# A change to a kernel

A Trainium2 kernel in Tile for eight cores. Each change is traced through the code before it is run; then its result is given, and at the end why.

## The inputs

From the reference program:

~~~python
kernel_name = 'mk_adj_preln_d1_adj_r2_ddd8a1'
~~~

The reference program's inputs, by name, type and shape, before any split over the cores:

~~~text
x: bfloat16 [64, 128, 128]
adj: bfloat16 [64, 128, 128]
L0_gnn_w_se: bfloat16 [3, 128]
L0_gnn_b_se: bfloat16 [3]
L0_gnn_conv1_w: bfloat16 [128, 128, 1]
L0_gnn_bn1_g: bfloat16 [128]
L0_gnn_bn1_b: bfloat16 [128]
L0_gnn_bn1_m: bfloat16 [128]
L0_gnn_bn1_v: bfloat16 [128]
L0_gnn_conv2_w: bfloat16 [128, 128, 17]
L0_gnn_bn2_g: bfloat16 [128]
L0_gnn_bn2_b: bfloat16 [128]
L0_gnn_bn2_m: bfloat16 [128]
L0_gnn_bn2_v: bfloat16 [128]
L0_gnn_w_msg: bfloat16 [128, 128]
L0_gnn_b_msg: bfloat16 [128]
L0_gnn_w_ih: bfloat16 [384, 256]
L0_gnn_b_ih: bfloat16 [384]
L0_gnn_w_hh: bfloat16 [384, 128]
L0_gnn_b_hh: bfloat16 [384]
~~~

## The kernel

This version passes the check below.

~~~python
from contextlib import ExitStack
import concourse.bass as bass
import concourse.tile as tile
from concourse import mybir
from concourse.libnrt import PhysicalAddress
from concourse.replica_groups import get_dma_mask_from_physical, logical_to_physical_core_id
from concourse.masks import make_identity
BF = mybir.dt.bfloat16
F32 = mybir.dt.float32
AF = mybir.ActivationFunctionType
OP = mybir.AluOpType
ET = mybir.EngineType
EPS = 1e-5
NCORE = 8
G = 8
CH = 4
def input_shard_spec():
    s = ("core_a", "core_b", "hbm")
    return {"x": (s, None, None), "adj": (s, None, None)}
def kernel(tc, ins, outs):
    nc = tc.nc
    out = outs[0]
    p = "L0_gnn_"
    V, S, P, T = nc.vector, nc.scalar, nc.gpsimd, nc.tensor
    with tc.tile_pool(name="const", bufs=1) as cp, \
         tc.tile_pool(name="work", bufs=1) as wp, \
         tc.tile_pool(name="rot", bufs=5) as rp, \
         tc.tile_pool(name="ps", bufs=8, space=bass.MemoryType.PSUM) as pp, \
         ExitStack() as es:
        def ps(name, tag="ps", bufs=6):
            return pp.tile([128, 512], F32, tag=tag, bufs=bufs, name=name)
        def psb(name, tag="ps", bufs=6):
            return pp.tile([128, 1024], BF, tag=tag, bufs=bufs, name=name)
        wz = cp.tile([128, 512], BF, name="wz")
        epst = cp.tile([128, 1], F32, name="epst")
        junk = cp.tile([128, 2], F32, name="junk")
        V.memset(epst[:], EPS)
        V.memset(wz[:], 0.0)
        x_sb = wp.tile([128, CH, 2, 128], BF, name="x_sb")
        m_sb = wp.tile([128, CH, 2, 128], BF, name="m_sb")
        w2_sb = cp.tile([128, 128, 17], BF, name="w2_sb")
        w1_sb = cp.tile([128, 128], BF, name="w1_sb")
        wm_sb = cp.tile([128, 128], BF, name="wm_sb")
        wih_sb = cp.tile([128, 3, 256], BF, name="wih_sb")
        whh_sb = cp.tile([128, 3, 128], BF, name="whh_sb")
        wse_sb = cp.tile([3, 128], BF, name="wse_sb")
        bn = {(l, q): cp.tile([128, 1], BF, name=f"bn{l}{q}") for l in (1, 2) for q in "vgmb"}
        bih = cp.tile([128, 3], BF, name="bih")
        bhh = cp.tile([128, 3], BF, name="bhh")
        bmsg = cp.tile([128, 128], BF, name="bmsg")
        bse = cp.tile([128, 3], BF, name="bse")
        V.memset(bmsg[:], 0.0)
        iz = cp.tile([128, 128], BF, name="iz")
        ident = cp.tile([128, 128], BF, name="ident")
        V.memset(iz[:], 0.0)
        xv = ins["x"][:, :, :].rearrange("b n d -> (b n) d").rearrange("(c p j) d -> p c (j d)", c=CH, j=2)
        mv = ins["adj"][:, :, :].rearrange("b n d -> (b n) d").rearrange("(c p j) d -> p c (j d)", c=CH, j=2)
        col = lambda n: ins[p + n][:].rearrange("(k p) -> p k", p=128)
        def bnload(eng, l, q):
            eng.dma_start(out=bn[l, q][:], in_=col(f"bn{l}_{q}"))
        xf = x_sb[:].rearrange("p c j d -> p c (j d)")
        es.enter_context(tc.manual_schedule(engines={ET.PE, ET.Activation, ET.DVE, ET.Pool}))
        nc.sync.dma_start(out=xf[:, 0:2], in_=xv[:, 0:2])
        bnload(nc.scalar, 1, "v")
        bnload(nc.gpsimd, 1, "g")
        nc.sync.dma_start(out=w2_sb[:].rearrange("o c k -> o (c k)"), in_=ins[p + "conv2_w"][:, :, :].rearrange("o c k -> o (c k)"))
        S.activation(out=junk[:, 0:1], in_=epst[:], func=AF.Sqrt)
        nc.scalar.dma_start(out=w1_sb[:], in_=ins[p + "conv1_w"][:, :, :].rearrange("o c k -> o (c k)"))
        bnload(nc.gpsimd, 1, "m")
        nc.sync.dma_start(out=xf[:, 2:4], in_=xv[:, 2:4])
        bnload(nc.gpsimd, 1, "b")
        bnload(nc.scalar, 2, "v")
        bnload(nc.gpsimd, 2, "m")
        bnload(nc.scalar, 2, "g")
        bnload(nc.gpsimd, 2, "b")
        P.affine_select(out=ident[:], in_=iz[:], compare_op=OP.not_equal, fill=1.0, base=0, pattern=[[-1, 128]], channel_multiplier=1)
        nc.gpsimd.dma_start(out=bse[:], in_=ins[p + "b_se"][:].rearrange("(a d) -> a d", a=1).to_broadcast([128, 3]))
        nc.gpsimd.dma_start(out=bmsg[0:1, :], in_=ins[p + "b_msg"][:].rearrange("(a d) -> a d", a=1))
        nc.sync.dma_start(out=m_sb[:].rearrange("p c j d -> p c (j d)"), in_=mv)
        nc.sync.dma_start(out=wse_sb[:], in_=ins[p + "w_se"][:, :])
        nc.sync.dma_start(out=wm_sb[:], in_=ins[p + "w_msg"][:, :])
        nc.sync.dma_start(out=wih_sb[:], in_=ins[p + "w_ih"][:, :].rearrange("(k o) c -> o k c", o=128))
        nc.sync.dma_start(out=whh_sb[:], in_=ins[p + "w_hh"][:, :].rearrange("(k o) c -> o k c", o=128))
        nc.sync.dma_start(out=bih[:], in_=col("b_ih"))
        nc.sync.dma_start(out=bhh[:], in_=col("b_hh"))
        half = cp.tile([128, 128], BF, name="half")
        nhalf = cp.tile([128, 128], BF, name="nhalf")
        ones = cp.tile([128, 128], BF, name="ones")
        blk8 = cp.tile([128, G, 128], BF, name="blk8")
        lrT = wp.tile([128, 2, 128], BF, name="lrT")
        lnm = cp.tile([128, G, 16], BF, name="lnm")
        rnm = cp.tile([128, G, 16], BF, name="rnm")
        blk = cp.tile([128, G], BF, name="blk")
        bone = cp.tile([128, G], BF, name="bone")
        st = wp.tile([128, CH * 2, 6], F32, name="st")
        mv2 = wp.tile([128, CH * 2, 2], F32, name="mv2")
        sd = wp.tile([128, CH * 2], F32, name="sd")
        rstd = wp.tile([128, CH * 2], F32, name="rstd")
        nmr = wp.tile([128, CH * 2], F32, name="nmr")
        bsd = cp.tile([128, 2], F32, name="bsd")
        brs = cp.tile([128, 2], F32, name="brs")
        bsc = cp.tile([128, 2], F32, name="bsc")
        bsm = cp.tile([128, 2], F32, name="bsm")
        bbi = cp.tile([128, 2], F32, name="bbi")
        hrz = cp.tile([128, 2], F32, name="hrz")
        hrt = cp.tile([128, 2], F32, name="hrt")
        nb = cp.tile([128, 2], F32, name="nb")
        xn = wp.tile([128, CH, 2, 128], BF, name="xn")
        hT = wp.tile([128, 1024], BF, name="hT")
        h1 = wp.tile([128, 1024], BF, name="h1")
        xcT = wp.tile([128, 1024], BF, name="xcT")
        nmpT = wp.tile([128, 1024], BF, name="nmpT")
        wt = cp.tile([128, 11, 128], BF, name="wt")
        wseT = cp.tile([128, 3], BF, name="wseT")
        wE = cp.tile([128, 9, 128], BF, name="wE")
        wO = cp.tile([128, 10, 128], BF, name="wO")
        wD = cp.tile([128, 2, 9, 128], BF, name="wD")
        h1s = wp.tile([128, G, 64], BF, name="h1s")
        qb = wp.tile([128, 1024], BF, name="qb")
        hq = wp.tile([128, 1024], BF, name="hq")
        mT = wp.tile([128, G, 128], BF, name="mT")
        E = wp.tile([128, G, 128], BF, name="E")
        A = wp.tile([128, G, 128], BF, name="A")
        msg = wp.tile([128, G, 128], BF, name="msg")
        rT = wp.tile([128, G, 128], BF, name="rT")
        sq = wp.tile([128, G, 3], F32, name="sq")
        sqs = wp.tile([128, G], F32, name="sqs")
        V.memset(rnm[:], 0.0)
        V.memset(lnm[:], 0.0)
        V.memset(lnm[:, :, 3:5], -1.0)
        V.memset(rnm[:, :, 5:7], -1.0)
        V.memset(bone[:], 1.0)
        V.memset(ones[:], 0.0)
        V.memset(ones[0:1, :], 1.0)
        P.affine_select(out=bone[:], in_=bone[:], compare_op=OP.is_ge, fill=0.0, base=0, pattern=[[-16, G]], channel_multiplier=1)
        P.affine_select(out=blk[:], in_=bone[:], compare_op=OP.is_ge, fill=0.0, base=15, pattern=[[16, G]], channel_multiplier=-1)
        P.memset(wO[:, 0, :], 0.0)
        P.memset(wO[:, 9, :], 0.0)
        P.tensor_copy(out=blk8[:], in_=blk[:].unsqueeze(2).to_broadcast([128, G, 128]))
        def bst(i):
            V.bn_stats(out=st[:, i, :], in_=x_sb[:, i // 2, i % 2, :])
        def bag(i):
            V.bn_aggr(out=mv2[:, i, :], in_=st[:, i, :])
        def rs(a, b, part):
            sl = slice(a, b)
            if part == 0:
                S.activation(out=sd[:, sl], in_=mv2[:, sl, 1], func=AF.Sqrt, bias=epst[:], scale=1.0)
            elif part == 1:
                V.reciprocal(out=rstd[:, sl], in_=sd[:, sl])
            else:
                V.scalar_tensor_tensor(out=nmr[:, sl], in0=mv2[:, sl, 0], scalar=-1.0, in1=rstd[:, sl], op0=OP.mult, op1=OP.mult)
        def norm(i, eng):
            c, j = i // 2, i % 2
            if eng is V:
                V.tensor_scalar(out=xn[:, c, j, :], in0=x_sb[:, c, j, :], scalar1=mv2[:, i, 0:1],
                                scalar2=rstd[:, i:i + 1], op0=OP.subtract, op1=OP.mult)
            else:
                S.activation(out=xn[:, c, j, :], in_=x_sb[:, c, j, :], func=AF.Relu,
                             scale=rstd[:, i:i + 1], bias=nmr[:, i:i + 1])
        def xT(c):
            pt = psb(f"pxT{c}")
            ptv = pt[:, 0:256].rearrange("d (j q) -> d j q", j=2)
            for j in range(2):
                T.transpose(ptv[:, j, :], xn[:, c, j, :], ident[:])
            return ptv
        def xTev(c, ptv, eng):
            o = hT[:, c * 256:(c + 1) * 256].rearrange("d (q j) -> d q j", j=2)
            i = ptv.rearrange("d j q -> d q j")
            if eng is V:
                V.tensor_scalar(out=o, in0=i, scalar1=0.0, scalar2=None, op0=OP.max)
            else:
                S.activation(out=o, in_=i, func=AF.Relu)
        def conv1(c):
            pc = ps(f"pc1_{c}")
            T.matmul(pc[:, 0:256], wt[:, 0, :], hT[:, c * 256:(c + 1) * 256], start=True, stop=True)
            return pc
        def conv1ev(c, pc):
            S.activation(out=h1[:, c * 256:(c + 1) * 256].rearrange("c (g j n) -> c g j n", g=2, j=2),
                         in_=pc[:, 0:256].rearrange("c (g n j) -> c g j n", g=2, j=2), func=AF.Relu, scale=bsc[:, 0:1], bias=bbi[:, 0:1])
        def conv1b():
            pc = ps("pc1_23", tag="cv", bufs=2)
            T.matmul(pc[:], wt[:, 0, :], hT[:, 512:1024], start=True, stop=True)
            return pc
        def conv1bev(pc):
            S.activation(out=h1[:, 512:1024].rearrange("c (g j n) -> c g j n", g=4, j=2),
                         in_=pc[:].rearrange("c (g n j) -> c g j n", g=4, j=2), func=AF.Relu, scale=bsc[:, 0:1], bias=bbi[:, 0:1])
        def w2tr(pw, taps):
            for i, k in enumerate(taps):
                T.transpose(pw[:, i * 128:(i + 1) * 128], w2_sb[:, :, k], ident[:])
        pwz = ps("pwz", tag="cv", bufs=2)
        def warm(n, w=512):
            for t in range(n):
                T.matmul(pwz[:, 0:w], wz[:, 0:128], wz[:, 0:w], start=True, stop=True)
        def wev(dst, pw, n, eng):
            (V.tensor_copy if eng is V else S.copy)(out=dst, in_=pw[:, 0:n])
        h1v = h1[:].rearrange("c (g j n) -> c j g n", g=G, j=2)
        pc2 = {}
        PIECES = [(0, 0, 256), (1, 256, 256), (2, 512, 256), (3, 768, 128), (3, 896, 128)]
        def win(d):
            return max(0, -d), min(64, 64 - d)
        def yv(i):
            W = PIECES[i][2]
            return pc2[i][:, 0:W].rearrange("o (g n j) -> o j g n", j=2, n=64)
        def conv2d(a, b):
            if a == 0:
                pc2[0] = ps("pc2_0", tag="cv", bufs=2)
            y = yv(0)
            steps = [(k, None) for k in (4, 0, 1, 2, 3, 5, 6, 7)] + [(k, j) for k in range(8) for j in range(2)] + [(8, None)]
            for n in range(a, b):
                k, j = steps[n]
                if j is None:
                    lo, hi = win(k - 4)
                    T.matmul(y[:, :, :, lo:hi], wE[:, k, :], h1v[:, :, 0:2, lo + k - 4:hi + k - 4], start=(n == 0), stop=(n == len(steps) - 1))
                else:
                    d = k - 4 + j
                    lo, hi = win(d)
                    T.matmul(y[:, j, :, lo:hi], wO[:, k + 1, :], h1v[:, 1 - j, 0:2, lo + d:hi + d], start=False, stop=False)
        ORD = (4, 0, 1, 2, 3, 5, 6, 7, 8)
        p1 = {}
        def convsum(c):
            (P if c == 3 else V).tensor_tensor(out=h1s[:, 2 * c:2 * c + 2, :], in0=h1v[:, 0, 2 * c:2 * c + 2, :], in1=h1v[:, 1, 2 * c:2 * c + 2, :], op=OP.add)
        def convP(c):
            p1[c] = ps(f"p1_{c}") if c < 3 else ps(f"p1_{c}", tag="cv", bufs=2)
            pv = p1[c][:, 0:128].rearrange("o (g n) -> o g n", g=2)
            for k in ORD:
                lo, hi = win(k - 4)
                T.matmul(pv[:, :, lo:hi], wE[:, k, :], h1s[:, 2 * c:2 * c + 2, lo + k - 4:hi + k - 4], start=(k == 4), stop=(k == 8))
        def convq(c):
            sl = slice(c * 256, c * 256 + 256)
            S.activation(out=qb[:, sl].rearrange("o (n j) -> o n j", j=2), in_=p1[c][:, 0:128].unsqueeze(2).to_broadcast([128, 128, 2]),
                         func=AF.Identity, scale=bsc[:, 1:2], bias=bbi[:, 1:2])
        def convh(c):
            sl = slice(c * 256, c * 256 + 256)
            (P if c > 1 else V).tensor_tensor(out=hq[:, sl], in0=hT[:, sl], in1=qb[:, sl], op=OP.add)
        def convY(i, j):
            _, t0, W = PIECES[i]
            if j == 0:
                pc2[i] = ps(f"pc2_{i}", tag="cv", bufs=2)
            g0, gn = t0 // 128, W // 128
            for k in ORD:
                lo, hi = win(k - 4)
                T.matmul(yv(i)[:, j, :, lo:hi], wD[:, j, k, :], h1v[:, 1 - j, g0:g0 + gn, lo + k - 4:hi + k - 4], start=(k == 4), stop=(k == 8))
        xrt = {}
        def xr(i):
            _, t0, W = PIECES[i]
            xr = xrt[i] = rp.tile([128, 256], BF, name="xr")
            V.scalar_tensor_tensor(out=xr[:, 0:W], in0=pc2[i][:, 0:W], scalar=bsc[:, 1:2], in1=(hq if i else hT)[:, t0:t0 + W], op0=OP.mult, op1=OP.add)
        def xc(i):
            _, t0, W = PIECES[i]
            xr = xrt[i]
            if i:
                V.tensor_scalar(out=xcT[:, t0:t0 + W], in0=xr[:, 0:W], scalar1=0.0, scalar2=None, op0=OP.max)
            else:
                V.tensor_scalar(out=xcT[:, t0:t0 + W], in0=xr[:, 0:W], scalar1=bbi[:, 1:2], scalar2=0.0, op0=OP.add, op1=OP.max)
        def bnp(l, step):
            k = slice(l - 1, l)
            if step == 0:
                S.activation(out=bsd[:, k], in_=bn[l, "v"][:], func=AF.Sqrt, bias=epst[:], scale=1.0)
            elif step == 1:
                V.reciprocal(out=brs[:, k], in_=bsd[:, k])
            elif step == 2:
                V.tensor_tensor(out=bsc[:, k], in0=brs[:, k], in1=bn[l, "g"][:], op=OP.mult)
            elif step == 3:
                V.tensor_tensor(out=bsm[:, k], in0=bsc[:, k], in1=bn[l, "m"][:], op=OP.mult)
            else:
                V.tensor_tensor(out=bbi[:, k], in0=bn[l, "b"][:], in1=bsm[:, k], op=OP.subtract)
        warm(8)
        warm(1, 128)
        bst(0)
        bnp(1, 0)
        bst(1)
        bag(0)
        bst(2)
        bag(1)
        rs(0, 2, 0)
        bst(3)
        bag(2)
        rs(0, 2, 1)
        bag(3)
        rs(2, 4, 0)
        norm(0, V)
        norm(1, V)
        rs(2, 4, 1)
        bnp(1, 1)
        norm(2, V)
        bnp(1, 2)
        norm(3, V)
        t0 = xT(0)
        xTev(0, t0, S)
        pw1 = psb("pw1")
        T.transpose(pw1[:, 0:128], w1_sb[:], ident[:])
        pA = psb("pw2_a")
        w2tr(pA, range(0, 16, 2))
        bnp(1, 3)
        V.tensor_copy(out=wt[:, 0, :], in_=pw1[:, 0:128])
        bnp(1, 4)
        c0 = conv1(0)
        t1 = xT(1)
        pB0 = psb("pw2_b0")
        w2tr(pB0, range(1, 9, 2))
        pB1 = psb("pw2_b1")
        w2tr(pB1, [9, 11, 13, 15, 16])
        wev(wE[:, 0:8, :].rearrange("c k o -> c (k o)"), pA, 1024, V)
        conv1ev(0, c0)
        xTev(1, t1, S)
        bst(4)
        bst(5)
        bag(4)
        bst(6)
        bag(5)
        bst(7)
        bag(6)
        wev(wO[:, 1:5, :].rearrange("c k o -> c (k o)"), pB0, 512, S)
        V.tensor_copy(out=wO[:, 5:9, :].rearrange("c k o -> c (k o)"), in_=pB1[:, 0:512])
        bag(7)
        bnp(2, 0)
        rs(4, 8, 0)
        V.tensor_copy(out=wE[:, 8, :], in_=pB1[:, 512:640])
        for j in range(2):
            P.tensor_tensor(out=wD[:, j], in0=wO[:, 1 - j:10 - j, :], in1=wE[:], op=OP.subtract)
        bnp(2, 1)
        pmk = psb("pmk")
        pmv = pmk[:].rearrange("d (c j q) -> d c j q", c=CH, j=2)
        conv2d(0, 12)
        c1 = conv1(1)
        conv1ev(1, c1)
        for c in range(CH):
            for j in range(2):
                T.transpose(pmv[:, c, j, :], m_sb[:, c, j, :], ident[:])
        pwm = psb("pwm")
        T.transpose(pwm[:, 0:128], wm_sb[:], ident[:])
        T.transpose(pwm[:, 128:131], wse_sb[:], ident[0:3, 0:3])
        conv2d(12, 25)
        V.tensor_scalar(out=half[:], in0=ident[:], scalar1=0.5, scalar2=None, op0=OP.mult)
        V.tensor_scalar(out=nhalf[:], in0=ident[:], scalar1=-0.5, scalar2=None, op0=OP.mult)
        rs(4, 8, 1)
        rs(4, 8, 2)
        norm(4, V)
        norm(7, S)
        norm(5, V)
        norm(6, V)
        t2 = xT(2)
        t3 = xT(3)
        srcs = [w1_sb[:], wm_sb[:]] + [wih_sb[:, k, 0:128] for k in range(3)] + \
               [wih_sb[:, k, 128:256] for k in range(3)] + [whh_sb[:, k, :] for k in range(3)]
        def gatew(a, b):
            pw = psb(f"pwg{a}")
            for k in range(a, b):
                T.transpose(pw[:, (k - a) * 128:(k - a + 1) * 128], srcs[k], ident[:])
            return pw
        pg8 = gatew(8, 11)
        pg2 = gatew(2, 8)
        V.tensor_copy(out=wseT[:], in_=pwm[:, 128:131])
        convsum(1)
        bnp(2, 2)
        def mTev(c):
            o = mT[:, c * 2:c * 2 + 2, :].rearrange("m g n -> m (g n)").rearrange("m (q j) -> m q j", j=2)
            S.copy(out=o, in_=pmv[:, c].rearrange("m j q -> m q j"))
        for c in range(2):
            mTev(c)
        def mTev2():
            o = mT[:, 4:8, :].rearrange("m g n -> m (g n)").rearrange("m (c q j) -> m c j q", c=2, j=2)
            V.tensor_copy(out=o, in_=pmv[:, 2:4])
        xTev(2, t2, V)
        xTev(3, t3, S)
        S.activation(out=junk[:, 1:2], in_=epst[:], func=AF.Exp)
        V.tensor_copy(out=wt[:, 1, :], in_=pwm[:, 0:128])
        bnp(2, 3)
        wev(wt[:, 8:11, :].rearrange("c k o -> c (k o)"), pg8, 384, V)
        pse = ps("pse")
        psv = pse[:, 0:24].rearrange("m (g k) -> m g k", g=G)
        for g in range(G):
            T.matmul(psv[:, g, :], hT[:, g * 128:(g + 1) * 128], wseT[:], start=True, stop=True)
        c23 = conv1b()
        convP(1)
        sb = lnm[:, :, 0:3]
        V.tensor_tensor(out=sb, in0=psv, in1=bse[:].unsqueeze(1).to_broadcast([128, G, 3]), op=OP.add)
        bnp(2, 4)
        conv1bev(c23)
        V.tensor_tensor(out=sq[:], in0=sb, in1=sb, op=OP.mult)
        V.tensor_scalar(out=rnm[:, :, 0:3], in0=sb, scalar1=2.0, scalar2=None, op0=OP.mult)
        V.tensor_reduce(out=sqs[:], in_=sq[:], axis=mybir.AxisListType.X, op=OP.add)
        V.tensor_copy(out=rnm[:, :, 3], in_=sqs[:])
        V.tensor_copy(out=lnm[:, :, 5], in_=sqs[:])
        V.tensor_tensor(out=rnm[:, :, 4], in0=sqs[:], in1=rnm[:, :, 3], op=OP.subtract)
        V.tensor_tensor(out=lnm[:, :, 6], in0=sqs[:], in1=rnm[:, :, 3], op=OP.subtract)
        def message(h):
            pm = ps(f"pm{h}")
            T.matmul(pm[:], ones[:], bmsg[:].unsqueeze(1).to_broadcast([128, 4, 128]), start=True, stop=False)
            for g in range(4):
                T.matmul(pm[:, g * 128:(g + 1) * 128], hT[:, (h * 4 + g) * 128:(h * 4 + g + 1) * 128], wt[:, 1, :], start=False, stop=(g == 3))
            return pm
        def messageev(h, pm):
            S.activation(out=msg[:, h * 4:(h + 1) * 4, :].rearrange("m g d -> m (g d)"), in_=pm[:], func=AF.Relu)
        pm0 = message(0)
        wev(wt[:, 2:8, :].rearrange("c k o -> c (k o)"), pg2, 768, V)
        pl = psb("pl")
        T.transpose(pl[:, 0:128], lnm[:].rearrange("m g k -> m (g k)"), ident[:])
        T.transpose(pl[:, 128:256], rnm[:].rearrange("m g k -> m (g k)"), ident[:])
        pm1 = message(1)
        messageev(0, pm0)
        convq(1)
        messageev(1, pm1)
        convY(1, 0)
        V.tensor_copy(out=lrT[:].rearrange("r a n -> r (a n)"), in_=pl[:, 0:256])
        for h in range(2):
            V.tensor_tensor(out=rT[:, h * 4:h * 4 + 4, :], in0=lrT[:, 1:2, :].to_broadcast([128, 4, 128]),
                            in1=blk8[:, h * 4:h * 4 + 4, :], op=OP.mult)
        px = []
        for h in range(2):
            px.append(ps(f"px{h}"))
            T.matmul(px[h][:], lrT[:, 0, :], rT[:, h * 4:(h + 1) * 4, :].rearrange("r g n -> r (g n)"), start=True, stop=True)
        for h in range(2):
            S.activation(out=E[:, h * 4:(h + 1) * 4, :].rearrange("m g n -> m (g n)"), in_=px[h][:], func=AF.Exp)
        convsum(2)
        xr(0)
        convh(1)
        xc(0)
        def Aev(h):
            V.tensor_tensor(out=A[:, h * 4:h * 4 + 4, :], in0=mT[:, h * 4:h * 4 + 4, :], in1=E[:, h * 4:h * 4 + 4, :], op=OP.mult)
        convY(1, 1)
        convP(2)
        Aev(0)
        xr(1)
        mTev2()
        xc(1)
        Aev(1)
        P.tensor_tensor(out=hrt[:], in0=bih[:, 0:2], in1=bhh[:, 0:2], op=OP.add)
        P.tensor_copy(out=nb[:, 0:1], in_=bih[:, 2:3])
        P.tensor_copy(out=nb[:, 1:2], in_=bhh[:, 2:3])
        P.tensor_scalar(out=hrz[:], in0=hrt[:], scalar1=0.5, scalar2=None, op0=OP.mult)
        pn = {}
        def nmp(h):
            pn[h] = ps(f"pn{h}")
            for g in range(4):
                T.matmul(pn[h][:, g * 128:(g + 1) * 128], msg[:, h * 4 + g, :], A[:, h * 4 + g, :], start=True, stop=True)
        def nmpev(h):
            wev(nmpT[:, h * 512:(h + 1) * 512], pn[h], 512, S)
        ov = out[:, :, :].rearrange("b n d -> (b n) d").rearrange("(r c p j) d -> p c r (j d)", r=NCORE, c=CH, j=2)
        tot = sum(mask_to0(0, r)[1] for r in range(1, NCORE))
        own = [wp.tile([128, 256], BF, name=f"own{i}") for i in range(len(PIECES))]
        recv = [wp.tile([128, NCORE - 1, 256], BF, name=f"recv{i}") for i in range(len(PIECES))]
        cc = es.enter_context(tc.collective(replica_groups=[list(range(8))], shared_outs=[t[:] for t in recv], sems=len(PIECES)))
        L = {}
        TM = (3, 4)
        zw = {i: (rp.tile([128, 256], BF, name=f"zh{i}", bufs=1), rp.tile([128, 256], BF, name=f"w{i}", bufs=1)) for i in range(5)}
        nz = {i: rp.tile([128, 256], BF, name=f"nz{i}", bufs=1) for i in TM}
        for i in (3, 4):
            for t in zw[i] + (nz[i],):
                P.memset(t[:], 0.0)
        hb = wp.tile([128, 1024], BF, name="hb")
        phs = {}
        def ghid(h):
            ph = phs[h] = ps(f"ph{h}")
            T.matmul(ph[:], wt[:, 10, :], hT[:, h * 512:(h + 1) * 512], start=True, stop=True)
        def ghidev(h):
            ph = phs[h]
            S.activation(out=hb[:, h * 512:(h + 1) * 512], in_=ph[:], func=AF.Identity, bias=nb[:, 1:2])
        def geo(i):
            c, t0, W = PIECES[i]
            return c, W, slice(t0, t0 + W), slice(t0 - c * 256, t0 - c * 256 + W)
        def g_mm(i, q):
            c, W, sl, ol = geo(i)
            D = L.setdefault(i, {})
            if q == "R":
                for k in ("r", "z", "rg", "n", "zt"):
                    D[k] = rp.tile([128, 256], BF, name=k)
            pt = D["p" + q] = ps(f"p{q}{i}")
            if q == "N":
                T.matmul(pt[:, 0:W], wt[:, 4, :], xcT[:, sl], start=True, stop=False)
                if i in TM:
                    T.matmul(pt[:, 0:W], half[:], hb[:, sl], start=False, stop=False)
                T.matmul(pt[:, 0:W], wt[:, 7, :], nmpT[:, sl], start=False, stop=False)
            else:
                for k, (src, b) in enumerate(((hT, 8), (xcT, 2), (nmpT, 5))):
                    T.matmul(pt[:, 0:W], wt[:, b + (q == "Z"), :], src[:, sl], start=(k == 0), stop=(k == 2))
        def g_r(i):
            c, W, sl, ol = geo(i)
            S.activation(out=L[i]["r"][:, 0:W], in_=L[i]["pR"][:, 0:W], func=AF.Tanh, bias=hrz[:, 0:1], scale=0.5)
        def g_z(i):
            c, W, sl, ol = geo(i)
            S.activation(out=L[i]["z"][:, 0:W], in_=L[i]["pZ"][:, 0:W], func=AF.Tanh, bias=hrz[:, 1:2], scale=0.5)
        def g_rg(i):
            c, W, sl, ol = geo(i)
            if i in TM:
                V.tensor_tensor(out=L[i]["rg"][:, 0:W], in0=L[i]["r"][:, 0:W], in1=hb[:, sl], op=OP.mult)
                return
            V.scalar_tensor_tensor(out=L[i]["rg"][:, 0:W], in0=L[i]["r"][:, 0:W], scalar=1.0, in1=hb[:, sl], op0=OP.add, op1=OP.mult)
        def g_zh(i, eng):
            c, W, sl, ol = geo(i)
            z, zt, zh = L[i]["z"], L[i]["zt"], zw[i][0]
            if i in TM:
                V.tensor_tensor(out=zh[:, ol], in0=z[:, 0:W], in1=hT[:, sl], op=OP.mult)
            elif eng is P:
                P.tensor_tensor(out=zt[:, 0:W], in0=z[:, 0:W], in1=hT[:, sl], op=OP.mult)
                P.tensor_tensor(out=zh[:, ol], in0=zt[:, 0:W], in1=hT[:, sl], op=OP.add)
            else:
                V.scalar_tensor_tensor(out=zh[:, ol], in0=z[:, 0:W], scalar=1.0, in1=hT[:, sl], op0=OP.add, op1=OP.mult)
        def g_h(i):
            c, W, sl, ol = geo(i)
            T.matmul(L[i]["pN"][:, 0:W], half[:], L[i]["rg"][:, 0:W], start=False, stop=True)
        def nt(i):
            c, W, sl, ol = geo(i)
            return nz[i][:, ol] if i in TM else L[i]["n"][:, 0:W]
        def g_n(i):
            c, W, sl, ol = geo(i)
            S.activation(out=nt(i), in_=L[i]["pN"][:, 0:W], func=AF.Tanh, bias=nb[:, 0:1])
        def g_w(i):
            c, W, sl, ol = geo(i)
            if i in TM:
                V.tensor_tensor(out=zw[i][1][:, ol], in0=L[i]["z"][:, 0:W], in1=nt(i), op=OP.mult)
            else:
                V.scalar_tensor_tensor(out=zw[i][1][:, ol], in0=L[i]["z"][:, 0:W], scalar=1.0, in1=nt(i), op0=OP.subtract, op1=OP.mult)
        def g_o(i, xadd):
            c, W, sl, ol = geo(i)
            zh, w = zw[i]
            po = L[i]["po"] = ps(f"po{i}")
            par = lambda t, j: t.rearrange("d (q j) -> d q j", j=2)[:, :, j]
            if xadd:
                T.matmul(po[:, 0:256], ident[:], x_sb[:, c, :, :].rearrange("p j d -> p (j d)"), start=True, stop=False)
            terms = [(zh[:], half), (w[:], nhalf)]
            if i in TM:
                terms = [(hT[:, c * 256:c * 256 + 256], half), (zh[:], half), (nz[i][:], half), (w[:], nhalf)]
            for k, (t, f) in enumerate(terms):
                for j in range(2):
                    T.matmul(po[:, j * 128:(j + 1) * 128], par(t, j), f[:], start=(k == 0 and j == 0 and not xadd), stop=(k == len(terms) - 1 and j == 1), skip_group_check=not xadd)
        def g_own(i, eng):
            c, W, sl, ol = geo(i)
            pr = slice(ol.start // 2, ol.stop // 2)
            if eng is S:
                S.copy(out=own[i][pr, :], in_=L[i]["po"][pr, 0:256])
            else:
                V.tensor_tensor(out=own[i][pr, :], in0=L[i]["po"][pr, 0:256], in1=x_sb[pr, c, :, :].rearrange("p j d -> p (j d)"), op=OP.add)
        part = lambda i: slice((PIECES[i][1] - PIECES[i][0] * 256) // 2, (PIECES[i][1] - PIECES[i][0] * 256 + PIECES[i][2]) // 2)
        def send(ids, engines, owns=()):
            for arm in tc.SwitchCoreId(engines, n=128):
                rank = arm.logical % 8
                base = arm.logical - rank
                dst = logical_to_physical_core_id(base, arm.node_id_4)
                pa = PhysicalAddress.from_phys(dst, node_id=arm.node_id_4)
                assert pa.rid == arm.pa.rid
                mask = get_dma_mask_from_physical(arm.pa.phys, dst)
                if rank == 0 and 0 in ids:
                    cc.wait_entry_barrier(synchronizes=[t[:] for t in recv])
                for i in ids:
                    pr = part(i)
                    if rank == 0:
                        cc.wait_inc(cc.sems[i], tot, acquire=[recv[i][pr]])
                        nc.sync.dma_start(out=ov[pr, PIECES[i][0], 1:], in_=recv[i][pr])
                    else:
                        cc.remote_dma(recv[i][pr, rank - 1, :], own[i][pr, :], remote_sem=cc.sems[i],
                                      pid=pa.pnc, routing_id=pa.rid, dma_engine_mask=mask)
                if rank == 0:
                    for i in owns:
                        nc.scalar.dma_start(out=ov[part(i), PIECES[i][0], 0], in_=own[i][part(i), :])
        nmp(0)
        ghid(0)
        convY(2, 0)
        convq(2)
        nmpev(0)
        ghidev(0)
        convsum(3)
        convh(2)
        g_mm(0, 'R')
        g_mm(0, 'N')
        g_mm(0, 'Z')
        nmp(1)
        convY(2, 1)
        convP(3)
        g_mm(1, 'R')
        g_mm(1, 'N')
        g_mm(1, 'Z')
        g_r(0)
        g_z(0)
        nmpev(1)
        convq(3)
        g_r(1)
        g_rg(0)
        xr(2)
        xc(2)
        g_rg(1)
        g_zh(0, P)
        convh(3)
        g_h(0)
        ghid(1)
        convY(3, 0)
        convY(3, 1)
        convY(4, 0)
        convY(4, 1)
        g_mm(2, 'R')
        g_mm(2, 'N')
        g_mm(2, 'Z')
        g_n(0)
        g_z(1)
        ghidev(1)
        g_r(2)
        g_w(0)
        xr(3)
        xc(3)
        g_zh(1, P)
        g_o(0, False)
        g_h(1)
        g_mm(3, 'R')
        g_mm(3, 'N')
        g_mm(3, 'Z')
        g_n(1)
        g_z(2)
        g_r(3)
        g_own(0, V)
        xr(4)
        xc(4)
        g_rg(2)
        g_w(1)
        g_rg(3)
        send([0], [ET.Pool, ET.SP])
        g_zh(2, P)
        g_h(2)
        g_mm(4, 'R')
        g_mm(4, 'N')
        g_mm(4, 'Z')
        g_o(1, True)
        g_h(3)
        g_n(2)
        g_z(3)
        g_r(4)
        g_n(3)
        g_z(4)
        g_own(1, S)
        g_zh(3, V)
        g_w(2)
        g_rg(4)
        g_zh(4, V)
        g_o(2, False)
        g_h(4)
        g_n(4)
        g_own(2, V)
        g_w(3)
        g_w(4)
        g_o(3, True)
        g_o(4, True)
        g_own(3, S)
        g_own(4, S)
        send([1, 2, 3, 4], [ET.Pool, ET.SP, ET.Activation], owns=range(5))
def mask_to0(base, r):
    m = get_dma_mask_from_physical(logical_to_physical_core_id(base + r, 0), logical_to_physical_core_id(base, 0))
    return m, bin(m).count("1")
~~~

## The check

Each version is built for the chip and then run in the instruction-level simulator with its race detector on. The run must end, and the outputs must be finite and agree with the reference within bounds. A version can fail by a data race, a semaphore race, a deadlock, NaN or inf, wrong values, a read of memory that it has not written, or a refusal by the build. The simulator fills memory that was never written with NaN and refuses most reads of bytes that still belong to an earlier tile. Tile gives a tile its slot at its first write; tiles of one tag take their slots in the order in which the code first writes them, while other ready work may be reordered; a deadlock over slots is found when the kernel is built.

## Change 1, to the kernel above

~~~diff
--- before.py
+++ after.py
@@ -217,8 +217,8 @@
                     T.matmul(y[:, j, :, lo:hi], wO[:, k + 1, :], h1v[:, 1 - j, 0:2, lo + d:hi + d], start=False, stop=False)
         ORD = (4, 0, 1, 2, 3, 5, 6, 7, 8)
         p1 = {}
-        def convsum(c):
-            (P if c == 3 else V).tensor_tensor(out=h1s[:, 2 * c:2 * c + 2, :], in0=h1v[:, 0, 2 * c:2 * c + 2, :], in1=h1v[:, 1, 2 * c:2 * c + 2, :], op=OP.add)
+        def convsum(c, eng=V):
+            eng.tensor_tensor(out=h1s[:, 2 * c:2 * c + 2, :], in0=h1v[:, 0, 2 * c:2 * c + 2, :], in1=h1v[:, 1, 2 * c:2 * c + 2, :], op=OP.add)
         def convP(c):
             p1[c] = ps(f"p1_{c}") if c < 3 else ps(f"p1_{c}", tag="cv", bufs=2)
             pv = p1[c][:, 0:128].rearrange("o (g n) -> o g n", g=2)
@@ -229,9 +229,9 @@
             sl = slice(c * 256, c * 256 + 256)
             S.activation(out=qb[:, sl].rearrange("o (n j) -> o n j", j=2), in_=p1[c][:, 0:128].unsqueeze(2).to_broadcast([128, 128, 2]),
                          func=AF.Identity, scale=bsc[:, 1:2], bias=bbi[:, 1:2])
-        def convh(c):
+        def convh(c, eng=V):
             sl = slice(c * 256, c * 256 + 256)
-            (P if c > 1 else V).tensor_tensor(out=hq[:, sl], in0=hT[:, sl], in1=qb[:, sl], op=OP.add)
+            eng.tensor_tensor(out=hq[:, sl], in0=hT[:, sl], in1=qb[:, sl], op=OP.add)
         def convY(i, j):
             _, t0, W = PIECES[i]
             if j == 0:
@@ -434,15 +434,15 @@
             pn[h] = ps(f"pn{h}")
             for g in range(4):
                 T.matmul(pn[h][:, g * 128:(g + 1) * 128], msg[:, h * 4 + g, :], A[:, h * 4 + g, :], start=True, stop=True)
-        def nmpev(h):
-            wev(nmpT[:, h * 512:(h + 1) * 512], pn[h], 512, S)
+        def nmpev(h, eng):
+            wev(nmpT[:, h * 512:(h + 1) * 512], pn[h], 512, eng)
         ov = out[:, :, :].rearrange("b n d -> (b n) d").rearrange("(r c p j) d -> p c r (j d)", r=NCORE, c=CH, j=2)
         tot = sum(mask_to0(0, r)[1] for r in range(1, NCORE))
         own = [wp.tile([128, 256], BF, name=f"own{i}") for i in range(len(PIECES))]
         recv = [wp.tile([128, NCORE - 1, 256], BF, name=f"recv{i}") for i in range(len(PIECES))]
         cc = es.enter_context(tc.collective(replica_groups=[list(range(8))], shared_outs=[t[:] for t in recv], sems=len(PIECES)))
         L = {}
-        TM = (3, 4)
+        TM = (2, 3, 4)
         zw = {i: (rp.tile([128, 256], BF, name=f"zh{i}", bufs=1), rp.tile([128, 256], BF, name=f"w{i}", bufs=1)) for i in range(5)}
         nz = {i: rp.tile([128, 256], BF, name=f"nz{i}", bufs=1) for i in TM}
         for i in (3, 4):
@@ -490,7 +490,7 @@
             c, W, sl, ol = geo(i)
             z, zt, zh = L[i]["z"], L[i]["zt"], zw[i][0]
             if i in TM:
-                V.tensor_tensor(out=zh[:, ol], in0=z[:, 0:W], in1=hT[:, sl], op=OP.mult)
+                eng.tensor_tensor(out=zh[:, ol], in0=z[:, 0:W], in1=hT[:, sl], op=OP.mult)
             elif eng is P:
                 P.tensor_tensor(out=zt[:, 0:W], in0=z[:, 0:W], in1=hT[:, sl], op=OP.mult)
                 P.tensor_tensor(out=zh[:, ol], in0=zt[:, 0:W], in1=hT[:, sl], op=OP.add)
@@ -554,92 +554,92 @@
                     for i in owns:
                         nc.scalar.dma_start(out=ov[part(i), PIECES[i][0], 0], in_=own[i][part(i), :])
         nmp(0)
+        convq(2)
         ghid(0)
         convY(2, 0)
-        convq(2)
-        nmpev(0)
+        nmpev(0, S)
+        convh(2, P)
+        g_mm(0, 'R')
         ghidev(0)
-        convsum(3)
-        convh(2)
-        g_mm(0, 'R')
+        convsum(3, V)
+        ghid(1)
+        g_mm(0, 'Z')
+        g_r(0)
+        ghidev(1)
         g_mm(0, 'N')
-        g_mm(0, 'Z')
+        g_rg(0)
+        g_mm(1, 'R')
+        g_z(0)
+        g_h(0)
+        convY(2, 1)
+        g_r(1)
+        g_zh(0, P)
+        g_n(0)
+        g_mm(1, 'Z')
+        g_rg(1)
         nmp(1)
-        convY(2, 1)
+        xr(2)
+        g_z(1)
         convP(3)
-        g_mm(1, 'R')
+        g_w(0)
+        nmpev(1, S)
+        xc(2)
+        g_o(0, False)
+        g_zh(1, V)
+        convq(3)
         g_mm(1, 'N')
-        g_mm(1, 'Z')
-        g_r(0)
-        g_z(0)
-        nmpev(1)
-        convq(3)
-        g_r(1)
-        g_rg(0)
-        xr(2)
-        xc(2)
-        g_rg(1)
-        g_zh(0, P)
-        convh(3)
-        g_h(0)
-        ghid(1)
+        g_own(0, V)
+        g_h(1)
         convY(3, 0)
+        g_n(1)
+        convY(4, 0)
+        send([0], [ET.Pool, ET.SP])
+        convh(3, P)
         convY(3, 1)
-        convY(4, 0)
+        g_w(1)
+        g_mm(2, 'R')
+        xr(3)
+        g_o(1, False)
         convY(4, 1)
-        g_mm(2, 'R')
+        g_r(2)
+        xc(3)
+        g_own(1, V)
+        g_mm(2, 'Z')
+        g_rg(2)
         g_mm(2, 'N')
-        g_mm(2, 'Z')
-        g_n(0)
-        g_z(1)
-        ghidev(1)
-        g_r(2)
-        g_w(0)
-        xr(3)
-        xc(3)
-        g_zh(1, P)
-        g_o(0, False)
-        g_h(1)
+        xr(4)
+        g_z(2)
+        g_h(2)
+        xc(4)
         g_mm(3, 'R')
+        g_mm(3, 'Z')
+        g_zh(2, V)
+        g_n(2)
+        g_mm(4, 'R')
+        g_r(3)
+        g_o(2, True)
+        g_w(2)
+        g_z(3)
+        g_rg(3)
+        g_r(4)
+        g_zh(3, P)
         g_mm(3, 'N')
-        g_mm(3, 'Z')
-        g_n(1)
-        g_z(2)
-        g_r(3)
-        g_own(0, V)
-        xr(4)
-        xc(4)
-        g_rg(2)
-        g_w(1)
-        g_rg(3)
-        send([0], [ET.Pool, ET.SP])
-        g_zh(2, P)
-        g_h(2)
-        g_mm(4, 'R')
+        g_h(3)
+        g_own(2, S)
+        g_rg(4)
+        g_mm(4, 'Z')
         g_mm(4, 'N')
-        g_mm(4, 'Z')
-        g_o(1, True)
-        g_h(3)
-        g_n(2)
-        g_z(3)
-        g_r(4)
         g_n(3)
+        g_h(4)
         g_z(4)
-        g_own(1, S)
-        g_zh(3, V)
-        g_w(2)
-        g_rg(4)
+        g_o(3, False)
+        g_w(3)
+        g_n(4)
         g_zh(4, V)
-        g_o(2, False)
-        g_h(4)
-        g_n(4)
-        g_own(2, V)
-        g_w(3)
+        g_o(4, False)
         g_w(4)
-        g_o(3, True)
-        g_o(4, True)
-        g_own(3, S)
-        g_own(4, S)
+        g_own(3, V)
+        g_own(4, V)
         send([1, 2, 3, 4], [ET.Pool, ET.SP, ET.Activation], owns=range(5))
 def mask_to0(base, r):
     m = get_dma_mask_from_physical(logical_to_physical_core_id(base + r, 0), logical_to_physical_core_id(base, 0))
~~~

### Trace

1. The diff, hunk by hunk.
- `convsum(c, eng=V)`: the engine becomes an argument; touches `h1s`, `h1v`.
- `convh(c, eng=V)`: the same; touches `hq`, `hT`, `qb`.
- `nmpev(h, eng)`: engine passed to `wev`; touches `nmpT` and PSUM `pn[h]`.
- `TM = (2, 3, 4)`: piece 2 takes the other gate form; adds tile `nz2`; affects `g_mm` N, `g_rg`, `g_zh`, `nt`, `g_w`, `g_o`. The loop `for i in (3, 4):` with `P.memset` is unchanged.
- `g_zh`: the TM branch uses `eng`.
- The tail schedule is rewritten: PSUM tags `ps` (6) and `cv` (2), `own`, `recv`, two sends.

2. Engine arguments. Earlier calls `convsum(1)`, `convsum(2)`, `convh(1)` carry no engine and fall to V, which they also used before. The tail has `convsum(3, V)`, `convh(2, P)`, `convh(3, P)`, `nmpev(0, S)` and `nmpev(1, S)`. Does any Pool operand lie in PSUM? `convh` reads `hT` and `qb`, and `g_zh(3, P)` reads `z` and `hT`, all SBUF; `pn[h]` is read by S only. The operands are legal.

3. The algebra of TM for piece 2. `g_mm(2, 'N')` now adds `half` times `hb[:, 512:768]`, and `g_rg` gives r·hb. With r a tanh, pN holds x + 0.5·hb + 0.5·r·hb, the same value as 0.5·(r+1)·hb. `g_o` sums 0.5h + 0.5zh + 0.5n − 0.5zn, equal to 0.5(z+1)h − 0.5(z−1)n. The form is right, provided all four terms are ready.

4. Slots of `cv`, two of them. Entering the tail, `pc2_0` and `pc2_1` have their readers `xr(0)` and `xr(1)` already in the code. `convY(2, 0)` takes one slot. `convP(3)` takes the other, with `pc2_1` released. `xr(2)` and `convq(3)` both stand before `convY(3, 0)`, so `pc2_3` and then `pc2_4` at `convY(4, 0)` find slots. Every release comes from an instruction printed earlier, so no cycle arises here.

5. Slots of `ps`, six. At the start `p1_2` is live, and `nmp(0)` makes two. `convq(2)` brings it to one, and `ph0` to two. After `nmpev(0, S)`, `pR0`, `ghidev(0)`, `ph1` and `pZ0` there are three. The middle: `pN0` and `pR1` stay while `g_z(0)` frees `pZ0`. Near the end `pR3`, `pZ3`, `pR4` and `po2` are live within a few lines of each other, four at most. Six are never exceeded, and releases again precede the takers.

6. Inputs of the gates. `hb[:, 512:1024]` is written by `ghidev(1)`, before `g_rg(2)` and `g_mm(2, 'N')`. `nmpev(1, S)` precedes `g_mm(2, 'R')`. `xc(2)`, `xc(3)` and `xc(4)` each precede the `g_mm` of their piece. `convh(3, P)` precedes `xr(3)` and `xr(4)`. Each `'R'` call comes first for its piece, so `D["r"]` and the rest exist. All these are in order.

7. Does piece 2 need a memset of its `zw` and `nz`? `geo(2)` has t0 = 512, c = 2, W = 256, so `ol` is 0:256. A write through `ol` fills the whole tile, so no memset is needed if the write precedes the read. Pieces 3 and 4 write halves, 0:128 and 128:256, and have the zeros beneath.

8. Now each `g_o` against its writers. Piece 0: `g_w(0)` stands before `g_o(0, False)`. Piece 1: `g_w(1)` stands before `g_o(1, False)`. Piece 2, in the added lines:
`g_zh(2, V)`, `g_n(2)`, `g_mm(4, 'R')`, `g_r(3)`, `g_o(2, True)`, `g_w(2)`.
Which tiles does `g_o(2, True)` read? Its terms are `[(hT[...], half), (zh[:], half), (nz[i][:], half), (w[:], nhalf)]`, with `w = zw[2][1]`. The only writer of that tile is `g_w(2)`: `V.tensor_tensor(out=zw[i][1][:, ol], ...)`. The memset loop runs over 3 and 4 only. In the old order `g_w(2)` came before `g_o(2, False)`.

9. Can something still order the write first? Dependencies are tracked from accesses in code order, so a later write becomes a write-after-read against `g_o(2)`, not its producer. PE is also under `tc.manual_schedule`. The tile `w2` has tag bufs=1 and no earlier user, so no bytes under that name exist when the two matmuls with `par(w[:], j)` are traced. The tile gets its slot only at its first write, which is later. This is a read of a tile never written, on every schedule and on every core.

10. Pieces 3 and 4. `g_o(3, False)` stands before `g_w(3)`, and `g_o(4, False)` before `g_w(4)`. There `w3` and `w4` were zeroed by Pool, so the reads are of written memory, but the −0.5·z·n term is lost. Those two pieces would give finite wrong values, a second and later fault.

11. The `False` form for pieces 3 and 4: the first matmul of `po` has start at k = 0, j = 0 and writes columns 0:128. The Trainium skill's PSUM page says that such a start clears the written bits of the whole bank, so j = 1 overwrites its own columns and later terms add. `g_own(3, V)` and `g_own(4, V)` then add x on the partitions of the piece. `g_o(2, True)` puts x in with `ident`, and `g_own(2, S)` copies, so x enters once.

12. The sends. `g_own(0, V)` precedes `send([0], ...)`, and all of `own` 1 to 4 are written before the last send. The arms are unchanged, and Pool's later work, `convh(3, P)` and `g_zh(3, P)`, is no input of the first send. No new wait is seen.

13. Weighing. The certain and first fault is `g_o(2, True)` reading `w2` before `g_w(2)` has written it; the wrong values of pieces 3 and 4 rank behind it. How the tool words the refusal (an unwritten tile, a tile without a slot, or NaN) is not shown in the printed lines. The forecast is a failure as a read of memory never written.

Verdict before the run: it reads memory that it has not written, or goes out of bounds (chance of passing: 3 in 100).

### Result

The version read memory that it had not written, or went out of bounds.

~~~text
concourse.bass_interp.WorkerFailure: Worker process crashed during simulation: 3 (exit code 1)
Worker 3 raised RuntimeError: Attempt to read data for sbuf tensor w2_496 (id: 90) accessed memory that's uninitialized
~~~

## Trying a fix

Step 8 found this fault: the `w2_496` of the message is the tile `w2`, read by `g_o(2, True)` before `g_w(2)` writes it; worker 3 reported it. The same slip, named in step 10, stands at pieces 3 and 4. Each `g_w` must precede its `g_o`.

~~~diff
--- before.py
+++ after.py
@@ -618,6 +618,6 @@
         g_mm(4, 'R')
         g_r(3)
+        g_w(2)
         g_o(2, True)
-        g_w(2)
         g_z(3)
         g_rg(3)
@@ -633,10 +633,10 @@
         g_h(4)
         g_z(4)
+        g_w(3)
         g_o(3, False)
-        g_w(3)
         g_n(4)
         g_zh(4, V)
+        g_w(4)
         g_o(4, False)
-        g_w(4)
         g_own(3, V)
         g_own(4, V)
~~~

Each `g_w` then follows the `g_z` and `g_n` it reads and precedes the matmuls that take its product, so `w2` is written and pieces 3 and 4 regain their last term. No tile is added and the PSUM slots stay within six and two. A hidden fault in the rewritten order or in the sends remains possible, but the remaining producers all stand before their readers, so a pass is likely. Chance of passing: 91 in 100.

The patched version passed the check.

The run confirms that the order of all three pairs passes the check; it was not run on a chip. The patch cures the fault and adds only the waits that the data needs. It gives up nothing of the change, since each engine keeps its own order of instructions. The hunks for pieces 3 and 4 were not tested alone, so the run does not prove that those values were wrong without them.

## Why change 1 failed

The deciding rule is stated in the check: a version fails by a read of memory that it has not written. Before the change, `g_w(2)` preceded `g_o(2, False)`, and piece 2 was not in `TM`, so `g_o` read only `zh` and `w` for it.

A chip would be harmed too: the code gives TensorE the operand before `g_w(2)` computes it, so piece 2 would be summed with whatever the bytes held.

The trace in hindsight. Step 8 decided it, with step 7 supplying that piece 2 needs the write before the read and step 9 that a later write cannot be a producer.

One bound in step 5 is loose: "four at most" is never reached. `g_r(3)` reads `pR3` before `g_o(2, True)` takes `po2`. In code order the live `ps` tiles there are `pZ3`, `pR4` and `po2`, and the whole tail peaks at three. The limit of six holds anyway.

The result settles step 13's doubt about the wording: the build accepted the order and the simulated read failed as uninitialized. Step 9's "on every core" is supported by the code; the message prints worker 3 alone. Step 10's fault was not reached in the failing run, and the patched version does not have it.

To carry over. When a schedule of helper calls is rewritten, check for each consumer call that every tile it reads has its producer call above it. When an index joins a set such as `TM`, check that either the initializing loop covers its tiles or its own writes fill them before the read, as those of piece 2 do once `g_w(2)` stands first.
